# A change to a kernel

A Trainium2 kernel in Tile. Each change is traced through the code before it is run; then its result is given, and at the end why.

## The kernel

This version passes the check below. Lines that stand in the diff are not repeated here, as marked.

~~~python
from collections import defaultdict
from contextlib import ExitStack
import concourse.bass as bass
import concourse.tile as tile
from concourse import mybir
from concourse.masks import make_identity
from concourse._compat import with_exitstack
F32 = mybir.dt.float32
I32 = mybir.dt.int32
AF = mybir.ActivationFunctionType
ALU = mybir.AluOpType
AX = mybir.AxisListType
PSUM = bass.MemoryType.PSUM
DRAM = bass.MemoryType.DRAM
@with_exitstack
def kernel_body(
    ctx: ExitStack,
    tc: tile.TileContext,
    x: bass.AP,
    src: bass.AP,
    mask: bass.AP,
    wqT: bass.AP,
    bq: bass.AP,
    wkT: bass.AP,
    bk: bass.AP,
    wvT: bass.AP,
    bv: bass.AP,
    lut: bass.AP,
    gate_idxT: bass.AP,
    up_idxT: bass.AP,
    down_idxT: bass.AP,
    out: bass.AP,
):
    nc = tc.nc
    P = 128
    B, C, T = x.shape
    HEADS, D = 16, 16
    LUT = lut.shape[0]
    INTER = gate_idxT.shape[1]
    NEG = 1.0e6
    EPS = 1e-5
    QK = 0.25
    NCH = T // P
    NCC = C // P
    NK = B * NCC
# ... lines 46 to 63 stand in the diff
    nc.vector.memset(eps, EPS)
    lut_b = cpool.tile([P, LUT], F32, tag="lut", name="lut_b")
    lut_x = cpool.tile([P, LUT // 2], I32, tag="lutx", name="lut_x")
    wg = wpool.tile([P, NH, INTER], F32, tag="wg", name="wg")
    wu = wpool.tile([P, NH, INTER], F32, tag="wu", name="wu")
    x2_d = [dpool.tile([P, T], F32, tag=f"x2_{k}", name=f"x2_{k}") for k in range(NK)]
    def row_stats(pool, mv, xt, name):
        st = pool.tile([P, 6], F32, tag="bn", name=f"bn_{name}")
        nc.vector.bn_stats(st, xt)
        nc.vector.bn_aggr(mv, st)
    def row_rstd(mv, rstd, nmr):
        nc.scalar.activation(rstd, mv[:, :, 1], AF.Sqrt, bias=eps)
        nc.vector.reciprocal(rstd, rstd)
        nc.vector.scalar_tensor_tensor(nmr, mv[:, :, 0], -1.0, rstd, ALU.mult, ALU.mult)
    lut_i = lut_b.bitcast(I32)
    def look_up(pool, dst, it, name):
        rows, n = it.shape
        v = nc.vector
        def new(tag):
            return pool.tile([P, n], I32, tag=tag, name=f"{tag}_{name}")[:rows]
        m, ops = [], []
        def low():
            m.append(new("b0"))
            v.tensor_scalar(m[0], it, 31, 31, ALU.logical_shift_left, ALU.arith_shift_right)
        def bit(i):
            m.append(new(f"b{i}"))
            v.tensor_scalar(m[i], it, 1 << i, None, ALU.bitwise_and)
        ops.append(low)
        for i in range(1, 4):
            ops.append(lambda i=i: bit(i))
        d = dst.bitcast(I32)
        got = {}
        def leaf(k, to):
            a, c = lut_x[:rows, k : k + 1], lut_i[:rows, 2 * k : 2 * k + 1]
            v.tensor_scalar(to, m[0], a, c, ALU.bitwise_and, ALU.bitwise_xor)
            got[k] = to
        def join(level, k, k2):
            v.copy_predicated(got[k], m[level], got[k2])
        ops.append(lambda: leaf(0, d))
        ops.append(lambda: leaf(1, new("ta")))
        ops.append(lambda: join(1, 0, 1))
        ops.append(lambda: leaf(2, new("tb")))
        ops.append(lambda: leaf(3, new("ta")))
        ops.append(lambda: join(1, 2, 3))
        ops.append(lambda: join(2, 0, 2))
        ops.append(lambda: leaf(4, new("tb")))
        ops.append(lambda: leaf(5, new("ta")))
        ops.append(lambda: join(1, 4, 5))
        ops.append(lambda: leaf(6, new("tc")))
        ops.append(lambda: leaf(7, new("ta")))
        ops.append(lambda: join(1, 6, 7))
        ops.append(lambda: join(2, 4, 6))
        ops.append(lambda: join(3, 0, 4))
        return ops
    xTs = {}
    def load_x2(pool, n, t):
        xt = pool.tile([P, T], F32, tag="x2", name=f"x2_{n}_{t}", bufs=4)
        nc.sync.dma_start(xt, x2_d[4 * n + t])
        return xt
    def prep_stats(pool, n):
        mv = pool.tile([P, 4, 2], F32, tag="mv", name=f"mv_{n}")
        rstd = pool.tile([P, 4], F32, tag="rs", name=f"rs_{n}")
        nmr = pool.tile([P, 4], F32, tag="nr", name=f"nr_{n}")
        xts = [load_x2(pool, n, t) for t in range(4)]
        for t in range(4):
            row_stats(pool, mv[:, t, :], xts[t], f"f{n}_{t}")
        row_rstd(mv, rstd, nmr)
        xTs[n] = xpool.tile([P, NH, 4 * P], F32, tag="xT", name=f"xT_{n}")
        xns = {}
        def norm(t):
            xns[t] = pool.tile([P, T], F32, tag="xn2", name=f"xn2_{n}_{t}", bufs=2)
            nc.vector.tensor_scalar(
# ... lines 136 to 142 stand in the diff
                    pt[:, h * P : (h + 1) * P], xn[:, h * P : (h + 1) * P], ident
                )
            nc.scalar.copy(
                xTs[n][:, :, t * P : (t + 1) * P], pt.rearrange("p (h r) -> p h r", r=P)
            )
        return norm, turn
    with ExitStack() as att:
        ac = att.enter_context(tc.tile_pool(name="att_const", bufs=1))
        p1 = att.enter_context(tc.tile_pool(name="att1", bufs=1))
        p2 = att.enter_context(tc.tile_pool(name="att2", bufs=2))
        pp = att.enter_context(tc.tile_pool(name="att_p", bufs=3))
        lp = att.enter_context(tc.tile_pool(name="lookup", bufs=1))
# ... lines 155 to 168 stand in the diff
        nmr1 = ac.tile([P, NK], F32, tag="nmr1", name="nmr1")
# ... lines 170 to 195 stand in the diff
        def norm1(b, eng):
            xn = inp[b][1]
            for o in range(NCC):
                i = b * NCC + o
                eng.tensor_scalar(
# ... lines 201 to 589 stand in the diff
    ("ctx_2048", False),
    ("mask_Bx1x2048_fk1", False),
    ("L0_xattn_Wq", True),
    ("L0_xattn_bq", False),
    ("L0_xattn_Wk", True),
    ("L0_xattn_bk", False),
    ("L0_xattn_Wv", True),
    ("L0_xattn_bv", False),
    ("L0_ffn_lut", False),
    ("L0_ffn_gate_idx", True),
    ("L0_ffn_up_idx", True),
    ("L0_ffn_down_idx", True),
]
_OUTS = [((16, 256, 512), "float32")]
def kernel(**inputs):
    import numpy as _np
    import concourse.bacc as _bacc
    import concourse.tile as _tile
    from concourse import mybir as _mybir
    from concourse.bass_utils import run_bass_kernel_spmd as _run
    nc = _bacc.Bacc("TRN2", target_bir_lowering=False, num_devices=1)
    arrays, args = {}, []
    for name, turned in _INS:
        a = _np.asarray(inputs[name])
        a = _np.ascontiguousarray(a.T if turned else a)
        arrays[f"in_{name}_dram"] = a
        args.append(
            nc.dram_tensor(
                f"in_{name}_dram", a.shape, _mybir.dt.from_np(a.dtype), kind="ExternalInput"
            ).ap()
        )
    for i, (shape, dtype) in enumerate(_OUTS):
        dt = _mybir.dt.from_np(_np.dtype(dtype))
        args.append(nc.dram_tensor(f"out_{i}_dram", shape, dt, kind="ExternalOutput").ap())
    with _tile.TileContext(nc) as tc:
        kernel_body(tc, *args)
    r = _run(nc, [arrays], core_ids=[0])
    return r.results[0]["out_0_dram"]
~~~

## The check

Each version is built for the chip and then run in the instruction-level simulator with its race detector on. The run must end, and the outputs must be finite and agree with the reference within bounds. A version can fail by a data race, a semaphore race, a deadlock, NaN or inf, wrong values, a read of memory that it has not written, or a refusal by the build. The simulator fills memory that was never written with NaN and refuses most reads of bytes that still belong to an earlier tile. Tile gives a tile its slot at its first write; tiles of one tag take their slots in the order in which the code first writes them, while other ready work may be reordered; a deadlock over slots is found when the kernel is built.

## Change 1, to the kernel above

~~~diff
--- before.py
+++ after.py
@@ -46,18 +46,17 @@
     NU = 2 * NK
     NH = T // P
     NO = (INTER + P - 1) // P
-    AHEAD = 14
-    NSTEP = 8 * NU
+    AHEAD = 7
+    NSTEP = NCH * NU
     PIECE = INTER // 4
     ctx.enter_context(tc.manual_schedule())
     cpool = ctx.enter_context(tc.tile_pool(name="const", bufs=1))
     wpool = ctx.enter_context(tc.tile_pool(name="ffnw", bufs=1))
     rpool = ctx.enter_context(tc.tile_pool(name="res", bufs=2))
-    xpool = ctx.enter_context(tc.tile_pool(name="xT", bufs=2))
+    xpool = ctx.enter_context(tc.tile_pool(name="xT", bufs=3))
     dpool = ctx.enter_context(tc.tile_pool(name="dram", bufs=1, space=DRAM))
-    ps_sc = ctx.enter_context(tc.tile_pool(name="ps_sc", bufs=6, space=PSUM))
-    ps_pv = ctx.enter_context(tc.tile_pool(name="ps_pv", bufs=1, space=PSUM))
-    ps_m = ctx.enter_context(tc.tile_pool(name="ps_m", bufs=1, space=PSUM))
+    ps_a = ctx.enter_context(tc.tile_pool(name="ps_a", bufs=2, space=PSUM))
+    ps_b = ctx.enter_context(tc.tile_pool(name="ps_b", bufs=4, space=PSUM))
     ident = cpool.tile([P, P], F32, tag="ident", name="ident")
     make_identity(nc, ident)
     eps = cpool.tile([P, 1], F32, tag="eps", name="eps")
@@ -136,7 +135,7 @@
                 xns[t], xts[t], rstd[:, t : t + 1], nmr[:, t : t + 1], ALU.mult, ALU.add
             )
         def turn(t):
-            pt = ps_m.tile([P, 512], F32, tag="m", name=f"pt_{n}_{t}")
+            pt = ps_b.tile([P, 512], F32, tag="b", name=f"pt_{n}_{t}")
             xn = xns.pop(t)
             for h in range(NH):
                 nc.tensor.transpose(
@@ -155,14 +154,14 @@
         wq = ac.tile([P, NCC, C], F32, tag="wq", name="wq")
         wk = ac.tile([P, NCC, C], F32, tag="wk", name="wk")
         wv = ac.tile([P, NCC, C], F32, tag="wv", name="wv")
-        bqc = ac.tile([P, NCC], F32, tag="bqc", name="bqc")
-        bkc = ac.tile([P, NCC], F32, tag="bkc", name="bkc")
         bvb = ac.tile([P, C], F32, tag="bvb", name="bvb")
-        mrow = ac.tile([B * NCH, P], F32, tag="mrow", name="mrow")
-        mcol = ac.tile([P, B * NCH], F32, tag="mcol", name="mcol")
+        rows = ac.tile([B * NCH + 2 * NCC, P], F32, tag="rows", name="rows")
+        cols = ac.tile([P, B * NCH + 2 * NCC], F32, tag="cols", name="cols")
+        bqc = cols[:, B * NCH : B * NCH + NCC]
+        bkc = cols[:, B * NCH + NCC : B * NCH + 2 * NCC]
         mrows = ac.tile([P, T], F32, tag="mrows", name="mrows")
         mq16, mk16 = mrows[0:B], mrows[32 : 32 + B]
-        zeros, ones = mrows[64:65], mrows[96:97]
+        zeros, ones = mrows[64:80], mrows[96:104]
         mcomp = ac.tile([P, B, 32], F32, tag="mcomp", name="mcomp")
         mv1 = ac.tile([P, NK, 2], F32, tag="mv1", name="mv1")
         rstd1 = ac.tile([P, NK], F32, tag="rstd1", name="rstd1")
@@ -170,26 +169,24 @@
         qps = [ac.tile([P, T], F32, tag=f"qp{i}", name=f"qp{i}") for i in range(4)]
         kps = [ac.tile([P, T], F32, tag=f"kp{i}", name=f"kp{i}") for i in range(4)]
         vas = [ac.tile([P, NCH, HEADS, 32], F32, tag=f"va{i}", name=f"va{i}") for i in range(2)]
-        def four(row):
-            return row.rearrange("p (o t) -> p o t", o=1).to_broadcast([1, 4, T])
-        def x_of(b):
-            return x[b].rearrange("(o p) t -> p o t", p=P)
-        def load_xs(b):
-            xs = p2.tile([P, NCC, T], F32, tag="xs", name=f"xs_{b}", bufs=2)
-            nc.sync.dma_start(xs, x_of(b))
-            return xs
-        def stats1(b, xs):
+        qds = [dpool.tile([8, 32, T], F32, tag=f"qd{i}", name=f"qd{i}") for i in range(2)]
+        kds = [dpool.tile([8, 32, T], F32, tag=f"kd{i}", name=f"kd{i}") for i in range(2)]
+        def eight(row):
+            return row.rearrange("p (o t) -> p o t", o=1).to_broadcast([1, 8, T])
+        def stats1(b):
             for o in range(NCC):
-                row_stats(p2, mv1[:, b * NCC + o, :], xs[:, o, :], f"a{b}_{o}")
+                xs = rpool.tile([P, T], F32, tag="x2", name=f"xs_{b}_{o}", bufs=4)
+                nc.sync.dma_start(xs, x[b, o * P : (o + 1) * P, :])
+                row_stats(p2, mv1[:, b * NCC + o, :], xs, f"a{b}_{o}")
         def rstd1_of(lo, hi):
             at = slice(lo * NCC, hi * NCC)
             row_rstd(mv1[:, at, :], rstd1[:, at], nmr1[:, at])
         inp = {}
         def load_b(b):
+            xn = p2.tile([P, NCC, T], F32, tag="xn", name=f"xn_{b}")
+            nc.sync.dma_start(xn, x[b].rearrange("(o p) t -> p o t", p=P))
             cx = p2.tile([P, NCC, T], F32, tag="ctx", name=f"ctx_{b}")
             nc.sync.dma_start(cx, src[b].rearrange("(o p) t -> p o t", p=P))
-            xn = p2.tile([P, NCC, T], F32, tag="xn", name=f"xn_{b}")
-            nc.sync.dma_start(xn, x_of(b))
             mb = p2.tile([P, T], F32, tag="mb", name=f"mb_{b}")
             nc.sync.dma_start(mb, mask[b, 0].partition_broadcast(P))
             inp[b] = (cx, xn, mb)
@@ -201,389 +198,374 @@
                     xn[:, o, :], xn[:, o, :], rstd1[:, i : i + 1], nmr1[:, i : i + 1],
                     ALU.mult, ALU.add,
                 )
+        nc.gpsimd.memset(zeros, 0.0)
+        nc.gpsimd.memset(ones, 1.0)
+        nc.gpsimd.dma_start(
+            rows[0 : B * NCH], mask.rearrange("b o (c p) -> (b o c) p", p=P)
+        )
+        for i, w in enumerate((bq, bk)):
+            at = B * NCH + NCC * i
+            nc.gpsimd.dma_start(rows[at : at + NCC], w.rearrange("(o p) -> o p", p=P))
+        nc.gpsimd.dma_start(mq16, mask[:, 0, :])
+        nc.gpsimd.dma_start(mk16, mask[:, 0, :])
         load_b(0)
-        nc.scalar.dma_start(wk, wkT.rearrange("(o p) n -> p o n", p=P))
-        nc.scalar.dma_start(wq, wqT.rearrange("(o p) n -> p o n", p=P))
-        nc.scalar.dma_start(bqc, bq.rearrange("(o p) -> p o", p=P))
-        nc.scalar.dma_start(bkc, bk.rearrange("(o p) -> p o", p=P))
-        nc.scalar.dma_start(mq16, mask[:, 0, :])
-        nc.scalar.dma_start(mk16, mask[:, 0, :])
-        nc.scalar.dma_start(mrow, mask.rearrange("b o (c p) -> (b o c) p", p=P))
-        nc.scalar.dma_start(wv, wvT.rearrange("(o p) n -> p o n", p=P))
-        nc.scalar.dma_start(bvb, bv.partition_broadcast(P))
-        nc.scalar.dma_start(lut_b, lut.partition_broadcast(P))
+        nc.sync.dma_start(wk, wkT.rearrange("(o p) n -> p o n", p=P))
+        nc.sync.dma_start(wq, wqT.rearrange("(o p) n -> p o n", p=P))
+        for i in range(2):
+            for d in (qds[i], kds[i]):
+                nc.sync.dma_start(
+                    d[:, 16:32, :].rearrange("h r t -> r h t"),
+                    zeros.rearrange("r (o t) -> r o t", o=1).to_broadcast([16, 8, T]),
+                )
+            nc.sync.dma_start(kds[i][:, 17, :], ones)
+        nc.sync.dma_start(wv, wvT.rearrange("(o p) n -> p o n", p=P))
+        nc.sync.dma_start(bvb, bv.partition_broadcast(P))
+        nc.sync.dma_start(lut_b, lut.partition_broadcast(P))
+        for t in vas:
+            nc.gpsimd.memset(t, 1.0)
         for h in range(8):
             nc.gpsimd.dma_start(
                 mcomp[16 * h : 16 * (h + 1)], mask[:, 0, :].rearrange("b (a f) -> a b f", f=32)
             )
-        nc.gpsimd.memset(zeros, 0.0)
-        nc.gpsimd.memset(ones, 1.0)
-        for t in kps + qps:
-            nc.gpsimd.memset(t, 0.0)
-        for t in kps:
-            nc.gpsimd.dma_start(t[17 : P : 32, :], four(ones))
-        for t in vas:
-            nc.gpsimd.memset(t, 1.0)
-        stats1(0, inp[0][1])
+        for o in range(NCC):
+            row_stats(p2, mv1[:, o, :], inp[0][1][:, o, :], f"a0_{o}")
         rstd1_of(0, 1)
         norm1(0, nc.vector)
-        nc.vector.tensor_scalar(bqc, bqc, QK, None, ALU.mult)
         nc.vector.tensor_scalar(mq16, mq16, NEG, None, ALU.mult)
         nc.vector.tensor_scalar(mk16, mk16, -1.0, None, ALU.add)
-        even, odd = lut_i.rearrange("p (k two) -> p two k", two=2)[:, 0], lut_i.rearrange(
-            "p (k two) -> p two k", two=2
-        )[:, 1]
-        nc.vector.tensor_tensor(lut_x, even, odd, ALU.bitwise_xor)
-        pm = ps_m.tile([P, 512], F32, tag="m", name="pmcol")
-        nc.tensor.transpose(pm[:, : B * NCH], mrow, ident[: B * NCH, : B * NCH])
-        nc.scalar.copy(mcol, pm[:, : B * NCH])
-        nat, mbank = {}, {}
-        def project(k, which, o):
+        pc = ps_b.tile([P, 512], F32, tag="b", name="pcols")
+        n = B * NCH + 2 * NCC
+        nc.tensor.transpose(pc[:, :n], rows, ident[:n, :n])
+        nc.vector.tensor_copy(cols, pc[:, :n])
+        nc.vector.tensor_scalar(bqc, bqc, QK, None, ALU.mult)
+        def lut_diff():
+            pairs = lut_i.rearrange("p (k two) -> p two k", two=2)
+            nc.vector.tensor_tensor(lut_x, pairs[:, 0], pairs[:, 1], ALU.bitwise_xor)
+        nat = {}
+        def project(k, which):
             b, oc = divmod(k, NCC)
             cx, xn, mb = inp[b]
             w, src_t = (wk, cx) if which == "k" else (wq, xn)
-            if o == 0:
-                mbank[0] = ps_m.tile([P, 512], F32, tag="m", name=f"p{which}_{k}")
-            nc.tensor.matmul(
-                mbank[0], w[:, o, oc * P : (oc + 1) * P], src_t[:, o, :],
-                start=(o == 0), stop=(o == NCC - 1),
-            )
-            if o == NCC - 1:
-                t = p1.tile([P, T], F32, tag=f"nat{which}", name=f"nat{which}_{k}")
-                if which == "k":
-                    nc.scalar.activation(t, mbank[0], AF.Identity, bias=bkc[:, oc : oc + 1])
-                else:
-                    nc.scalar.activation(
-                        t, mbank[0], AF.Identity, bias=bqc[:, oc : oc + 1], scale=QK
-                    )
-                nc.gpsimd.tensor_tensor(t, t, mb, ALU.mult)
-                nat[which, k] = t
-        def spread(k, e):
+            ps = ps_b.tile([P, 512], F32, tag="b", name=f"p{which}_{k}")
+            for o in range(NCC):
+                nc.tensor.matmul(
+                    ps, w[:, o, oc * P : (oc + 1) * P], src_t[:, o, :],
+                    start=(o == 0), stop=(o == NCC - 1),
+                )
+            t = p1.tile([P, T], F32, tag=f"nat{which}", name=f"nat{which}_{k}")
+            if which == "k":
+                nc.scalar.activation(t, ps, AF.Identity, bias=bkc[:, oc : oc + 1])
+            else:
+                nc.scalar.activation(t, ps, AF.Identity, bias=bqc[:, oc : oc + 1], scale=QK)
+            nc.gpsimd.tensor_tensor(t, t, mb, ALU.mult)
+            nat[which, k] = t
+        def send(k, which):
+            b = k // NCC
+            d, m16 = (kds, mk16) if which == "k" else (qds, mq16)
+            nc.sync.dma_start(d[k % 2][:, 16, :], eight(m16[b : b + 1]))
+            nc.sync.dma_start(d[k % 2][:, 0:16, :], nat.pop((which, k)))
+        def fetch(k, e):
             i = 2 * (k % 2) + e
-            b = k // NCC
-            for which, tiles, m16 in (("k", kps, mk16), ("q", qps, mq16)):
-                f = nat[which, k]
-                for j in range(4):
-                    at = 32 * j + 16 * e
-                    nc.sync.dma_start(tiles[i][32 * j : 32 * j + 16, :], f[at : at + 16, :])
-                nc.sync.dma_start(tiles[i][16 : P : 32, :], four(m16[b : b + 1]))
-                if e == 1:
-                    nat.pop((which, k))
-            nc.sync.dma_start(qps[i][17 : P : 32, :], four(zeros))
+            for d, tiles in ((kds, kps), (qds, qps)):
+                nc.sync.dma_start(tiles[i], d[k % 2].rearrange("(j e) r t -> e j r t", e=2)[e])
         def project_v(k, i):
             b, half = divmod(k, 2)
             cx = inp[b][0]
             c = 2 * half + i
-            if i == 0:
-                mbank[0] = ps_m.tile([P, 512], F32, tag="m", name=f"pv_{b}_{half}")
-            ps = mbank[0]
+            ps = ps_b.tile([P, 512], F32, tag="b", name=f"pv_{b}_{c}")
             for o in range(NCC):
                 nc.tensor.matmul(
-                    ps[:, i * C : (i + 1) * C], cx[:, o, c * P : (c + 1) * P], wv[:, o, :],
+                    ps[:, :C], cx[:, o, c * P : (c + 1) * P], wv[:, o, :],
                     start=(o == 0), stop=(o == NCC - 1),
                 )
-            if i == 1:
-                vt = p1.tile([P, 2, C], F32, tag="vt", name=f"vt_{b}_{half}")
-                nc.scalar.copy(vt, ps.rearrange("p (c n) -> p c n", n=C))
-                va = vas[b % 2]
-                for cc in range(2):
-                    nc.gpsimd.tensor_tensor(vt[:, cc], vt[:, cc], bvb, ALU.add)
-                for cc in range(2):
-                    c = 2 * half + cc
-                    m = mcol[:, b * NCH + c : b * NCH + c + 1]
-                    v4 = vt[:, cc].rearrange("p (h e d) -> p e h d", e=2, d=D)
-                    a4 = va[:, c].rearrange("p (h e) d -> p e h d", e=2)
-                    for e in range(2):
-                        nc.gpsimd.tensor_scalar(
-                            a4[:, e, :, 16 * e : 16 * e + 16], v4[:, e], m, None, ALU.mult
+            vt = p2.tile([P, C], F32, tag="vt", name=f"vt_{b}_{c}")
+            nc.scalar.copy(vt, ps[:, :C])
+            nc.gpsimd.tensor_tensor(vt, vt, bvb, ALU.add)
+            v4 = vt.rearrange("p (h e d) -> p e h d", e=2, d=D)
+            a4 = vas[b % 2][:, c].rearrange("p (h e) d -> p e h d", e=2)
+            m = cols[:, b * NCH + c : b * NCH + c + 1]
+            for e in range(2):
+                nc.gpsimd.tensor_scalar(
+                    a4[:, e, :, 16 * e : 16 * e + 16], v4[:, e], m, None, ALU.mult
+                )
+        nms, pts, us = {}, {}, {}
+        def scores(sa, sb):
+            ua, ca = divmod(sa, NCH) if sa is not None else (None, None)
+            ub, cb = divmod(sb, NCH) if sb is not None else (None, None)
+            if ca == 0:
+                nms[ua] = p2.tile([P, 4, NCH], F32, tag="nm", name=f"nm_{ua}")
+            if sb is not None:
+                pts[sb] = pp.tile([P, 4, T], F32, tag="pt", name=f"pt_{ub}_{cb}")
+            pairs = []
+            for half in range(2):
+                pa = None
+                pbs = {}
+                if sa is not None:
+                    pa = ps_a.tile([P, 2, 512], F32, tag="a", name=f"pa_{ua}_{ca}_{half}")
+                for jj in range(2):
+                    if sa is not None:
+                        j = 2 * half + jj
+                        at = slice(32 * j, 32 * j + 32)
+                        nc.tensor.matmul(
+                            pa[:, jj, :], qps[ua % 4][at, ca * P : (ca + 1) * P],
+                            kps[ua % 4][at, :], start=True, stop=True,
                         )
-        nms, pts, accs, us = {}, {}, {}, {}
-        def quad(a, p):
-            prods = []
-            half = p % 2 if a is None else a % 2
-            if a is not None:
-                u, r = divmod(a, 8)
-                c = r // 2
-                if r == 0:
-                    nms[u] = p2.tile([P, NCH, 4], F32, tag="nm", name=f"nm_{u}")
-                qp, kp = qps[u % 4], kps[u % 4]
-                for jj in range(2):
-                    j = 2 * half + jj
-                    prods.append((jj, "a", u, c, j, qp, kp))
-            if p is not None:
-                u, r = divmod(p, 8)
-                c = r // 2
-                qp, kp = qps[u % 4], kps[u % 4]
-                ph = 1 - (p % 2)
-                if r % 2 == 0:
-                    pts[u, c] = pp.tile([P, 4, T], F32, tag="pt", name=f"pt_{u}_{c}")
-                for jj in range(2):
-                    prods.append((jj, "b", u, c, 2 * ph + jj, qp, kp))
-            prods.sort(key=lambda w: (w[0], w[1]))
-            made = []
-            for jj, kind, u, c, j, qp, kp in prods:
-                ps = ps_sc.tile([P, 512], F32, tag="sc", name=f"p{kind}_{u}_{c}_{j}")
-                w, m = (qp, kp) if kind == "a" else (kp, qp)
-                r = 32 * j
-                nc.tensor.matmul(
-                    ps, w[r : r + 32, c * P : (c + 1) * P], m[r : r + 32, :],
-                    start=True, stop=True,
-                )
-                made.append((kind, u, c, j, ps))
-            for kind, u, c, j, ps in made:
-                if kind == "a":
+                    if sb is not None:
+                        j = 2 * (1 - half) + jj
+                        at = slice(32 * j, 32 * j + 32)
+                        pb = ps_b.tile([P, 512], F32, tag="b", name=f"pb_{ub}_{cb}_{j}")
+                        nc.tensor.matmul(
+                            pb, kps[ub % 4][at, cb * P : (cb + 1) * P],
+                            qps[ub % 4][at, :], start=True, stop=True,
+                        )
+                        pbs[j] = pb
+                pairs.append((half, pa, pbs))
+            for half, pa, pbs in pairs:
+                if pa is not None:
                     nc.vector.tensor_reduce(
-                        nms[u][:, c, j : j + 1], ps, AX.X, ALU.max, negate=True
+                        nms[ua][:, 2 * half : 2 * half + 2, ca], pa, AX.X, ALU.max, negate=True
                     )
-                else:
-                    nc.scalar.activation(pts[u, c][:, j, :], ps, AF.Exp)
+                for j, pb in pbs.items():
+                    nc.scalar.activation(pts[sb][:, j, :], pb, AF.Exp)
         def turn_max(u):
-            ps = ps_m.tile([P, 512], F32, tag="m", name=f"pmx_{u}")
-            nm = nms.pop(u).rearrange("p c j -> p (c j)")
+            ps = ps_b.tile([P, 512], F32, tag="b", name=f"pmx_{u}")
+            nm = nms.pop(u).rearrange("p j c -> p (j c)")
             nc.tensor.transpose(ps[: 4 * NCH, :P], nm, ident)
             mx = p2.tile([4 * NCH, P], F32, tag="mx", name=f"mx_{u}")
             nc.scalar.copy(mx, ps[: 4 * NCH, :P])
-            for c in range(NCH):
-                nc.sync.dma_start(
-                    qps[u % 4][17 : P : 32, c * P : (c + 1) * P], mx[4 * c : 4 * c + 4, :]
-                )
-        def apply_v(u, c):
+            nc.sync.dma_start(
+                qps[u % 4][17 : P : 32, :].rearrange("j (c t) -> j c t", t=P), mx
+            )
+        def apply_v(u, half):
             k, e = divmod(u, 2)
             b, oc = divmod(k, NCC)
-            va = vas[b % 2]
-            if c == 0:
-                accs[u] = ps_pv.tile([P, 512], F32, tag="pv", name=f"pv_{u}")
-            pt = pts.pop((u, c))
-            for j in range(4):
-                nc.tensor.matmul(
-                    accs[u][32 * j : 32 * j + 32, :], va[:, c, 8 * oc + 2 * j + e, :], pt[:, j, :],
-                    start=(c == 0), stop=(c == NCH - 1),
-                )
-            if c == NCH - 1:
-                us[u] = rpool.tile([P, T], F32, tag=f"us{e}", name=f"us_{u}")
-                nc.scalar.copy(us[u], accs.pop(u))
+            ps = ps_b.tile([P, 512], F32, tag="b", name=f"pv_{u}_{half}")
+            for i in range(2):
+                c = 2 * half + i
+                pt = pts.pop(NCH * u + c)
+                for j in range(4):
+                    nc.tensor.matmul(
+                        ps[32 * j : 32 * j + 32, :], vas[b % 2][:, c, 8 * oc + 2 * j + e, :],
+                        pt[:, j, :], start=(i == 0), stop=(i == 1),
+                    )
+            us[u, half] = rpool.tile([P, T], F32, tag=f"us{half}", name=f"us_{u}_{half}")
+            nc.scalar.copy(us[u, half], ps)
         dens, rbs = {}, {}
+        def add_halves(u):
+            a, b = us[u, 0], us.pop((u, 1))
+            nc.gpsimd.tensor_tensor(a, a, b, ALU.add)
         def take_sums(k, e):
             if e == 0:
-                dens[k] = rpool.tile([P, 32], F32, tag="den", name=f"den_{k}")
-            for j in range(4):
-                d = dens[k][32 * j + 16 * e : 32 * j + 16 * e + 16, :]
-                at = 32 * j + 16 * (1 - e)
-                s = us[2 * k + e][at : at + 1, :]
-                nc.sync.dma_start(d, s.rearrange("p (a f) -> p a f", f=32))
+                dens[k] = p2.tile([P, 32], F32, tag="den", name=f"den_{k}")
+            s = us[2 * k + e, 0][16 * (1 - e) : P : 32, :]
+            nc.sync.dma_start(
+                dens[k][64 * e : 64 * e + 64, :], s.rearrange("j (a f) -> j a f", f=32)
+            )
         def merge(k):
-            b = us.pop(2 * k + 1)
+            a, b = us[2 * k, 0], us.pop((2 * k + 1, 0))
             for j in range(4):
                 at = slice(32 * j + 16, 32 * j + 32)
-                nc.sync.dma_start(us[2 * k][at, :], b[at, :])
+                nc.sync.dma_start(a[at, :], b[at, :])
         def invert(k):
             d = dens[k]
             nc.vector.reciprocal(d, d)
             nc.vector.tensor_tensor(d, d, mcomp[:, k // NCC, :], ALU.mult)
         def send_sums(k):
-            dd = dpool.tile([8, T], F32, tag=f"dd{k % 2}", name=f"dd_{k}")
-            nc.sync.dma_start(dd.rearrange("h (a f) -> (h a) f", f=32), dens.pop(k))
-            rbs[k] = dd
+            d = dens.pop(k)
+            rd = dpool.tile([8, T], F32, tag=f"rd{k % 2}", name=f"rd_{k}")
+            for e in range(2):
+                nc.sync.dma_start(
+                    rd.rearrange("(j e) t -> e j t", e=2)[e], d[64 * e : 64 * e + 64, :]
+                )
+            rbs[k] = rd
         def spread_sums(k):
-            rb = rpool.tile([P, T], F32, tag="rb", name=f"rb_{k}")
+            rb = rpool.tile([P, T], F32, tag="rb", name=f"rb_{k}", bufs=1)
             nc.sync.dma_start(
-                rb,
-                rbs[k].rearrange("h (o t) -> h o t", o=1).to_broadcast([8, 16, T]),
+                rb, rbs[k].rearrange("h (o t) -> h o t", o=1).to_broadcast([8, 16, T])
             )
             b, oc = divmod(k, NCC)
-            xr = rpool.tile([P, T], F32, tag="xr", name=f"xr_{k}")
+            xr = rpool.tile([P, T], F32, tag="xr", name=f"xr_{k}", bufs=1)
             nc.sync.dma_start(xr, x[b, oc * P : (oc + 1) * P, :])
             rbs[k] = (rb, xr)
         def finish_rows(k):
             rb, xr = rbs.pop(k)
-            u = us.pop(2 * k)
+            u = us.pop((2 * k, 0))
             nc.gpsimd.tensor_tensor(u, u, rb, ALU.mult)
             nc.gpsimd.tensor_tensor(u, u, xr, ALU.add)
             nc.sync.dma_start(x2_d[k], u)
-        lumps, after = {}, defaultdict(list)
+        lumps, after = defaultdict(list), defaultdict(list)
+        for u in range(NU):
+            lumps[4 * u + 2].append(lambda u=u: apply_v(u, 0))
+            lumps[4 * u + 4].append(lambda u=u: apply_v(u, 1))
+            after[4 * u + 5].append(lambda u=u: add_halves(u))
         for k in range(NK):
-            t = 16 * k
-            for i, s in enumerate((t - 31, t - 29)):
-                lumps[s] = lambda k=k, i=i: project(k, "k", i)
-            for i, s in enumerate((t - 25, t - 23)):
-                lumps[s] = lambda k=k, i=i: project(k, "q", i)
-            for i, s in enumerate((t - 19, t - 17)):
-                lumps[s] = lambda k=k, i=i: project_v(k, i)
-            lumps[t - 5] = lambda k=k: turn_max(2 * k)
-            lumps[t + 5] = lambda k=k: turn_max(2 * k + 1)
-            after[t - 21].append(lambda k=k: spread(k, 0))
-            after[t - 16].append(lambda k=k: spread(k, 1))
-            after[t + 10].append(lambda k=k: take_sums(k, 0))
-            after[t + 18].append(lambda k=k: (take_sums(k, 1), merge(k)))
-            after[t + 21].append(lambda k=k: invert(k))
-            after[t + 22].append(lambda k=k: send_sums(k))
-            after[t + 24].append(lambda k=k: spread_sums(k))
-            after[t + 27].append(lambda k=k: finish_rows(k))
+            t = 8 * k
+            lumps[t - 17].append(lambda k=k: project(k, "k"))
+            lumps[t - 13].append(lambda k=k: project(k, "q"))
+            lumps[t - 15].append(lambda k=k: project_v(k, 0))
+            lumps[t - 11].append(lambda k=k: project_v(k, 1))
+            lumps[t - 3].append(lambda k=k: turn_max(2 * k))
+            lumps[t + 1].append(lambda k=k: turn_max(2 * k + 1))
+            after[t - 15].append(lambda k=k: send(k, "k"))
+            after[t - 12].append(lambda k=k: send(k, "q"))
+            after[t - 10].append(lambda k=k: fetch(k, 0))
+            after[t - 8].append(lambda k=k: fetch(k, 1))
+            after[t + 6].append(lambda k=k: take_sums(k, 0))
+            after[t + 10].append(lambda k=k: (take_sums(k, 1), merge(k)))
+            after[t + 12].append(lambda k=k: invert(k))
+            after[t + 13].append(lambda k=k: send_sums(k))
+            after[t + 14].append(lambda k=k: spread_sums(k))
+            after[t + 16].append(lambda k=k: finish_rows(k))
         for b in range(1, B):
-            after[max(-33, 32 * b - 52)].append(lambda b=b: load_b(b))
-            after[32 * b - 40].append(lambda b=b: norm1(b, nc.gpsimd))
-        xss = {}
-        for n, b in enumerate(range(1, B)):
-            s = -31 + 2 * n if b < 4 else 8 * (b - 4)
-            after[s - 4].append(lambda b=b: xss.update({b: load_xs(b)}))
-            after[s].append(lambda b=b: stats1(b, xss.pop(b)))
+            after[16 * b - 26].append(lambda b=b: load_b(b))
+            after[16 * b - 19].append(lambda b=b: norm1(b, nc.gpsimd))
+            after[-14 + b if b < 4 else 4 * (b - 4)].append(lambda b=b: stats1(b))
         for lo, hi in ((1, 4), (4, 10), (10, B)):
-            s = -26 if lo == 1 else 8 * (hi - 4) - 6
+            s = -10 if lo == 1 else 4 * (hi - 4) - 3
             after[s].append(lambda lo=lo, hi=hi: rstd1_of(lo, hi))
+        after[-10].append(lut_diff)
         pieces = [
             (w, idx, h, k)
             for k in range(4)
             for w, idx in ((wg, gate_idxT), (wu, up_idxT))
             for h in range(NH)
         ]
-        def load_piece(i):
+        EARLY = 24
+        its = {}
+        def load_piece(pool, i):
             w, idx, h, k = pieces[i]
-            it = lp.tile([P, PIECE], I32, tag="idx", name=f"idx_{i}", bufs=2)
+            it = pool.tile([P, PIECE], I32, tag="idx", name=f"idx_{i}", bufs=2)
             nc.sync.dma_start(it, idx[h * P : (h + 1) * P, k * PIECE : (k + 1) * PIECE])
-            return it
-        its = {}
-        def piece_ops(i):
-            w, idx, h, k = pieces[i]
-            return look_up(lp, w[:, h, k * PIECE : (k + 1) * PIECE], its[i], f"{i}")
-        def next_piece(i):
-            if i + 1 < len(pieces):
-                its[i + 1] = load_piece(i + 1)
-        queue = []
-        state = {"piece": 0, "ops": []}
-        def fill_step(credit):
-            spent = state.get("over", 0.0)
-            while spent < credit:
-                if not state["ops"]:
-                    i = state["piece"]
-                    if i >= len(pieces):
-                        break
-                    if i not in its:
-                        its[i] = load_piece(i)
-                    state["ops"] = piece_ops(i)
-                    next_piece(i)
-                    state["piece"] = i + 1
-                state["ops"].pop(0)()
-                spent += LOOKUP_US
-            state["over"] = spent - credit
-        LOOKUP_US = 0.33
-        its[0] = load_piece(0)
-        first = min(after)
-        last_event = max(after)
-        total_steps = NSTEP + 2
+            its[i] = it
+        def lookups(pool, lo, hi):
+            load_piece(pool, lo)
+            for i in range(lo, hi):
+                w, idx, h, k = pieces[i]
+                ops = look_up(pool, w[:, h, k * PIECE : (k + 1) * PIECE], its.pop(i), f"{i}")
+                if i + 1 < hi:
+                    load_piece(pool, i + 1)
+                for op in ops:
+                    op()
+                    yield
+        early = lookups(lp, 0, EARLY)
         blocks = {}
-        for s in range(first, total_steps):
-            a = s + AHEAD
-            a = a if 0 <= a < NSTEP else None
-            p = s if 0 <= s < NSTEP else None
-            if a is not None or p is not None:
-                quad(a, p)
-            if s >= 2 and s % 2 == 0:
-                u, r = divmod(s - 2, 8)
-                if u < NU:
-                    apply_v(u, r // 2)
-            if s in lumps:
-                lumps.pop(s)()
+        for s in range(min(min(after), min(lumps)), NSTEP + 2):
+            sa = s + AHEAD if 0 <= s + AHEAD < NSTEP else None
+            sb = s if 0 <= s < NSTEP else None
+            if sa is not None or sb is not None:
+                scores(sa, sb)
+            for fn in lumps.pop(s, ()):
+                fn()
             for fn in after.pop(s, ()):
                 fn()
-            if s >= -14:
-                fill_step(0.39)
-            if s in (NSTEP - 34, NSTEP - 18):
-                n = (s - NSTEP + 34) // 16
+            if s >= -AHEAD:
+                for _ in range(2 if s % 8 else 1):
+                    next(early, None)
+            if s in (NSTEP - 17, NSTEP - 9):
+                n = (s - NSTEP + 17) // 8
                 blocks[n] = prep_stats(rpool, n)
-            if NSTEP - 32 <= s < NSTEP:
-                n, t2 = divmod(s - NSTEP + 32, 16)
-                if t2 in (0, 6, 8, 12):
-                    blocks[n][0]((0, 6, 8, 12).index(t2))
-                if t2 in (1, 7, 9, 13):
-                    blocks[n][1]((1, 7, 9, 13).index(t2))
+            if s >= NSTEP - 16:
+                n, t2 = divmod(s - NSTEP + 16, 8)
+                if n < 2:
+                    if t2 % 2 == 0:
+                        blocks[n][0](t2 // 2)
+                    else:
+                        blocks[n][1](t2 // 2)
+        for s in sorted(lumps):
+            for fn in lumps[s]:
+                fn()
         for s in sorted(after):
             for fn in after[s]:
                 fn()
-        fill_step(1e9)
+        for _ in early:
+            pass
     with ExitStack() as ffn:
         wd_pool = ffn.enter_context(tc.tile_pool(name="wd", bufs=1))
         lp = ffn.enter_context(tc.tile_pool(name="lookup2", bufs=1))
         f1 = ffn.enter_context(tc.tile_pool(name="ffn1", bufs=1))
-        f2 = ffn.enter_context(tc.tile_pool(name="ffn2", bufs=2))
         wd = wd_pool.tile([P, NO, T], F32, tag="wd", name="wd")
         nblocks = NK // 4
+        FIRST = 3
         def rows_of(o):
             return min(P, INTER - o * P)
-        dops, dits = [], {}
-        def load_d(o):
-            it = lp.tile([P, T], I32, tag="idxd", name=f"idx_d{o}", bufs=2)
-            rows = rows_of(o)
-            nc.sync.dma_start(it[:rows], down_idxT[o * P : o * P + rows, :])
-            dits[o] = it[:rows]
-        load_d(0)
-        left = {"o": 0}
-        def fill_d(n):
-            for _ in range(n):
-                if not dops:
-                    o = left["o"]
-                    if o >= NO:
-                        return
-                    dops.extend(look_up(lp, wd[: rows_of(o), o, :], dits[o], f"d{o}"))
-                    if o + 1 < NO:
-                        load_d(o + 1)
-                    left["o"] = o + 1
-                dops.pop(0)()
-        hts = {}
-        def gate_up(n, between=None):
-            xT = xTs.pop(n)
-            hts[n] = []
+        def lookups_d():
             for o in range(NO):
                 rows = rows_of(o)
-                at = slice(o * P, o * P + rows)
-                pg = ps_sc.tile([P, 512], F32, tag="sc", name=f"pg_{n}_{o}")
-                pu = ps_sc.tile([P, 512], F32, tag="sc", name=f"pu_{n}_{o}")
-                for ps, w in ((pg, wg), (pu, wu)):
-                    for h in range(NH):
-                        nc.tensor.matmul(
-                            ps[:rows], w[:, h, at], xT[:, h, :],
-                            start=(h == 0), stop=(h == NH - 1),
-                        )
-                sg = f2.tile([P, 4 * P], F32, tag="sg", name=f"sg_{n}_{o}")
-                nc.scalar.activation(sg[:rows], pg[:rows], AF.Silu)
-                ht = f1.tile([P, 4 * P], F32, tag="ht", name=f"ht_{n}_{o}", bufs=2 * NO + 2)
-                nc.vector.tensor_tensor(ht[:rows], sg[:rows], pu[:rows], ALU.mult)
-                hts[n].append((ht, rows))
-                if between is not None:
-                    between(o)
-        def down(n, between=None):
+                it = lp.tile([P, T], I32, tag="idx", name=f"idx_d{o}", bufs=2)
+                nc.sync.dma_start(it[:rows], down_idxT[o * P : o * P + rows, :])
+                for op in look_up(lp, wd[:rows, o, :], it[:rows], f"d{o}"):
+                    op()
+                    yield
+        hts = {n: [] for n in range(nblocks)}
+        def gate_up(n, o):
+            rows = rows_of(o)
+            at = slice(o * P, o * P + rows)
+            ps = ps_a.tile([P, 2, 512], F32, tag="a", name=f"pgu_{n}_{o}")
+            for i, w in enumerate((wg, wu)):
+                for h in range(NH):
+                    nc.tensor.matmul(
+                        ps[:rows, i, :], w[:, h, at], xTs[n][:, h, :],
+                        start=(h == 0), stop=(h == NH - 1),
+                    )
+            sg = rpool.tile([P, 4 * P], F32, tag="us0", name=f"sg_{n}_{o}")
+            nc.scalar.activation(sg[:rows], ps[:rows, 0, :], AF.Silu)
+            ht = f1.tile([P, 4 * P], F32, tag="ht", name=f"ht_{n}_{o}", bufs=FIRST * NO + 2)
+            nc.vector.tensor_tensor(ht[:rows], sg[:rows], ps[:rows, 1, :], ALU.mult)
+            hts[n].append((ht, rows))
+        def down(n):
             hs = hts.pop(n)
-            xrs = [load_x2(f2, n, t) for t in range(4)]
+            xrs = [load_x2(rpool, n, t) for t in range(4)]
             for t in range(4):
-                po = ps_sc.tile([P, 512], F32, tag="sc", name=f"po_{n}_{t}")
+                po = ps_b.tile([P, 512], F32, tag="b", name=f"po_{n}_{t}")
                 for o, (ht, rows) in enumerate(hs):
                     nc.tensor.matmul(
                         po, ht[:rows, t * P : (t + 1) * P], wd[:rows, o, :],
                         start=(o == 0), stop=(o == NO - 1),
                     )
-                ob = f2.tile([P, T], F32, tag="ob", name=f"ob_{n}_{t}", bufs=3)
+                ob = rpool.tile([P, T], F32, tag="us1", name=f"ob_{n}_{t}")
                 nc.vector.tensor_tensor(ob, po, xrs[t], ALU.add)
                 b, o = divmod(4 * n + t, NCC)
                 nc.sync.dma_start(out[b, o * P : (o + 1) * P, :], ob)
         def preparing(n):
-            if n >= nblocks:
-                return None
             fn = {}
-            def between(o):
-                if o == 1:
+            def at(i):
+                if n >= nblocks:
+                    return
+                if i == 0:
                     fn["norm"], fn["turn"] = prep_stats(rpool, n)
-                if o in (2, 4, 6, 8):
-                    fn["norm"](o // 2 - 1)
-                if o in (3, 5, 7, 9):
-                    fn["turn"](o // 2 - 1)
-            return between
-        gate_up(0, lambda o: fill_d(10))
-        prep2 = preparing(2)
-        gate_up(1, lambda o: (fill_d(10), prep2(o)))
-        fill_d(1000)
-        down(0)
-        down(1)
-        for n in range(2, nblocks):
-            gate_up(n, preparing(n + 1))
+                elif 1 <= i <= 8:
+                    fn["turn" if i % 2 == 0 else "norm"]((i - 1) // 2)
+            return at
+        late = lookups(lp, EARLY, len(pieces))
+        late_d = lookups_d()
+        def fill(n):
+            for _ in range(n):
+                if next(late, 1) == 1:
+                    next(late_d, None)
+        prep = preparing(2)
+        for i in range(9):
+            prep(i)
+        for o in range(NO):
+            for n in range(FIRST):
+                gate_up(n, o)
+                fill(11)
+        for _ in late:
+            pass
+        for _ in late_d:
+            pass
+        for n in range(FIRST):
+            xTs.pop(n)
+        prep = preparing(FIRST)
+        for n in range(FIRST):
+            down(n)
+            for i in range(3 * n, 3 * n + 3):
+                prep(i)
+        for n in range(FIRST, nblocks):
+            prep = preparing(n + 1)
+            for o in range(NO):
+                gate_up(n, o)
+                prep(o)
+            xTs.pop(n)
             down(n)
 _INS = [
     ("x", False),
~~~

### Trace

1. Hunks in order.
- Hunk 1: `AHEAD` 7, `NSTEP = NCH * NU`, `xT` bufs 3; PSUM becomes `ps_a` (2 slots of two banks) and `ps_b` (4 slots of one bank).
- Hunk 2: `turn` uses tag `b`.
- Hunk 3: `rows`/`cols` replace `mrow`, `mcol`, `bqc`, `bkc`; `zeros` is partitions 64:80, `ones` 96:104.
- Hunk 4: DRAM tiles `qds`, `kds`; `stats1` loads into `rpool` tag `x2`.
- Hunk 5: prologue, `send`/`fetch`, `scores`, split `apply_v`, new `den` layout, new schedule, lookups as generators with `EARLY = 24`, FFN interleaved with `fill(11)`.

2. Constants and space. B=16, C=256, T=512 give NCH=4, NCC=2, NK=32, NU=64, NH=4, NSTEP=256. PSUM holds 2×2 + 4 = 8 banks, the full count. INTER is not printed, so the SBUF total cannot be formed; visible growth is 8 KiB for the third `xT` slot and NO more `ht` slots of 2 KiB, against the removal of `xs` (8 KiB) and `f2`.

3. Prologue. `rows` is [68,128]: rows 0:64 from the mask, 64:66 from `bq`, 66:68 from `bk`, all written before the transpose. `cols` is written whole by `tensor_copy(cols, pc[:, :n])` before `bqc` is scaled. Rows 16:32 of `qds`/`kds` are zeroed, `kds[i][:, 17, :]` gets `ones`, and `send` writes rows 0:16 and 16, so `fetch` reads 32 written rows per head. Group j of tile e is head 2j+e, as in the old `spread`.

4. Attention order for unit u. The first max-side product is at s = 4u−7, the last at 4u−4. For u=2k, `fetch(k, 0)` is at t−10, first use t−7, `turn_max` at t−3, first Exp-side product at t. For u=2k+1: fetch t−8, use t−3 to t, `turn_max` t+1, Exp side t+4. The tile `kps[i]` is fetched again at t+6 (e=0, last read t+3) and t+8 (e=1, last read t+7). `nm` is now `(j c)`, and the destination `j c t` walks the 16 rows of `mx` in that order.

5. Slots. `pt` has 3 slots: pts[0], pts[1], pts[2] are written at s=0,1,2, `apply_v(0, 0)` at s=2 frees two, pts[3] and pts[4] follow, and `apply_v(0, 1)` at s=4 frees two more; three are live at most. `us0`: units 2k and 2k+1 are written at t+2 and t+6; unit 2k+2 at t+10 finds both slots held, since `merge(k)` comes in `after[t + 10]` and reads both, and `finish_rows(k)` at t+16 releases unit 2k. Does the ScalarE copy at t+10 wait for ever? It needs unit 2k+1 freed by `merge(k)`, which needs `add_halves(2k+1)` at t+9 only, so it can be met. The copy at t+14 (unit 2k+3) needs unit 2k freed by `finish_rows(k)`, issued at t+16.

6. Step 5 rests on where `us0` lives: `rpool` has `bufs=2` and the tile call gives no `bufs`. At t+14 the live tiles are unit 2k (until t+16) and unit 2k+2, so the copy blocks ScalarE until `finish_rows(k)` and its store end. That chain needs `invert(k)` (VectorE, t+12), `send_sums`, `spread_sums` (t+14) and every instruction queued ahead of them. On the sync queue before t+16 stand `take_sums(k+1, 0)` at t+14, needing `add_halves(2k+2)` at t+13 and the copy at t+12, both earlier; `send(k+3... )` and `fetch`.

7. Those queue neighbours need numbers. With t' = t+24 (k+3): `project_v(k+3, 1)` at t+13, `send(k+3, "q")` at t+12, `fetch(k+3, 0)` at t+14, `fetch(k+3, 1)` at t+16. With t'' = t+32: `project(k+4, "k")` is at t+15. It issues `nc.scalar.activation(t, ps, ...)` on ScalarE and then `nc.gpsimd.tensor_tensor(t, t, mb, ALU.mult)` on GpSimd, both at step t+15.

8. The cycle. The Trainium skill, page "PSUM — Partial Sum Buffer", states that the ScalarE, VectorE and GpSimd queues are strict FIFO. In code order under `tc.manual_schedule()`:
- ScalarE: `nc.scalar.copy(us[u, half], ps)` for unit 2k+3 at step 4(2k+3)+2 = t+14 waits for a `us0` slot.
- The slot belongs to unit 2k, released after the two GpSimd operations and the store of `finish_rows(k)` at t+16.
- GpSimd: the mask multiply of `project(k+4, "k")` at t+15 stands ahead of them and waits for its activation.
- That activation stands behind the blocked copy on ScalarE.

The other slot, unit 2k+2, is released only by `finish_rows(k+1)` at t+24. For k=0: units 0, 1 written at s=2, 6; unit 2 at s=10 takes the slot of unit 1; unit 3 at s=14 needs the slot of unit 0, freed at s=16; `project(4, "k")` is at 32−17 = 15. The passing code used tags `us{e}`, which kept even units two deep and odd units apart; tags `us{half}` put all half-0 tiles in one pair of slots. Independently of GpSimd, `fetch(3, 1)` at s=16 on the sync queue waits for the reads of `kps[3]` by unit 3 at s=15, whose `b` slots are freed by Exp instructions queued behind the blocked copy; `after[16]` lists `finish_rows(0)` first, so this second path does not add a cycle.

9. Could reordering open it? Ready work may be reordered, which would let `finish_rows(0)` pass the multiply on GpSimd, as its inputs are all issued by s=14. How far `manual_schedule` permits this is not printed. The same question arises at s=10: the copy of unit 2 waits on `merge(0)`, issued later in code on the sync queue, behind DMAs whose producers all precede s=10 or run on other engines, which resolves. In strict code order the cycle at s=14 stands.

10. Remaining places. `den` rows are (e, j, a), `rd` row 2j+e gets `d[64e+16j...]`, and `mcomp` repeats every 16 partitions, so the mask still lines up. `rstd1_of(4, 10)` at s=21 follows `stats1(9)` at 20 and precedes `norm1(4)` at 45. `load_b(1)` at −10 precedes `norm1(1)` at −3, with `rstd1_of(1, 4)` at −10 after `stats1(3)` at −11. `lut_diff` at −10 precedes the first lookup at −7.

11. FFN. Pieces 24 to 31 cover columns from 3·INTER/4 on and cost 8×19 = 152 operations; `fill(11)` three times per o gives 33, so they end during o=4. Column 3·INTER/4 is first read at chunk about 0.75·NO, and `preparing` uses indices to 9 in the passing code, so NO ≥ 10 and that chunk is 7 or later. `x2` slots in `down(n)` with `prep(0)` are taken in turn and freed by earlier work.

12. Weighing. No wrong value or unwritten read was found. The `us0` shortage at s=14 forms a cycle through ScalarE and GpSimd in code order, and a deadlock over slots is found at build. An SBUF refusal is possible but cannot be summed. The forecast is a deadlock, with a pass possible if GpSimd work is reordered.

Verdict before the run: it deadlocks (chance of passing: 22 in 100).

### Result

The version deadlocked.

~~~text
DeadlockException: Deadlock detected!
Tile us_3_0_1005 (needed by I-1006, InstTensorCopy from kernel.py::352) is waiting for a slot of tag 'us0' of pool 'res' (bufs=2); all of that tag's slots are held by us_0_0_524, us_2_0_840.
Tile pb_3_3_1_1032 (needed by I-1033, InstMatmult from kernel.py::317) is waiting for a slot of tag 'b' of pool 'ps_b' (bufs=4); all of that tag's slots are held by pb_3_3_0_1029, pb_3_3_2_1022, pb_3_3_3_1025, pv_3_0_996.
If the tiles on a line above must be live at the same time, raise bufs= for their tag or give some of them another tag.
  line 606, in kernel: with _tile.TileContext(nc) as tc:
~~~

## Trying a fix

Step 8 found it: `us_3_0` waits while `us_0_0` and `us_2_0` hold both `us0` slots; three are needed. Step 11 missed the same slip: `down(1)` loads `x2` ahead of three norms of block 3 that free those slots, so those norms must precede it.

~~~diff
--- before.py
+++ after.py
@@ -349,5 +349,7 @@
                         pt[:, j, :], start=(i == 0), stop=(i == 1),
                     )
-            us[u, half] = rpool.tile([P, T], F32, tag=f"us{half}", name=f"us_{u}_{half}")
+            us[u, half] = rpool.tile(
+                [P, T], F32, tag=f"us{half}", name=f"us_{u}_{half}", bufs=3 - half
+            )
             nc.scalar.copy(us[u, half], ps)
         dens, rbs = {}, {}
@@ -508,5 +510,5 @@
                         start=(h == 0), stop=(h == NH - 1),
                     )
-            sg = rpool.tile([P, 4 * P], F32, tag="us0", name=f"sg_{n}_{o}")
+            sg = rpool.tile([P, 4 * P], F32, tag="us0", name=f"sg_{n}_{o}", bufs=3)
             nc.scalar.activation(sg[:rows], ps[:rows, 0, :], AF.Silu)
             ht = f1.tile([P, 4 * P], F32, tag="ht", name=f"ht_{n}_{o}", bufs=FIRST * NO + 2)
@@ -559,5 +561,5 @@
         for n in range(FIRST):
             down(n)
-            for i in range(3 * n, 3 * n + 3):
+            for i in range(9 if n == 0 else 0):
                 prep(i)
         for n in range(FIRST, nblocks):
~~~

With three `us0` slots, the holders at t+10, t+14 and t+18 never exceed three, and each reused slot is freed by earlier code. All block 3 norms now precede `down(1)`, so its `x2` loads wait on nothing later. The new slot adds 2 KiB per partition, and INTER is not printed, so a space refusal remains possible. A value fault hidden by the deadlock is the other risk; a pass is more likely. Chance of passing: 80 in 100.

The patched version passed the check.

The run confirms that three `us0` slots suffice; the patched version was not run on a chip. The patch cures the fault, for 2 KiB per partition. The `x2` hunk was not run alone, so its fault is unproven, and "must precede" is too strong: a tag of its own for the loads of `down` would also remove that wait, if its slots fit. Preparing block 3 is no longer spread over `down(1)` and `down(2)`.

## Why change 1 failed

The deciding rule comes from the message: tiles of one tag that are live together must fit its `bufs`, unless the awaited release can go ahead of the waiting write. The passing kernel's `us{e}` gave odd units their own slots; there, with t = 16k, an even unit written at t+8 was freed at t+27, before its slot was needed at t+40. The message's second line is a consequence: Exp reads stand behind the blocked copy.

On a chip. The build stops while the instructions are being ordered, so no program exists and nothing reaches a chip.

The trace in hindsight. Step 8 decided it, naming units 0, 2 and 3 as the message does. The result settles step 9: reordering did not open the cycle.

Step 5, "at t+9 only", is false: freeing unit 2k+1 also needs `take_sums(k, 1)`, and `merge(k)` follows `take_sums(k, 0)`. Step 5, "reads both", is also false: `nc.sync.dma_start(a[at, :], b[at, :])` reads unit 2k+1 and writes unit 2k.

Step 11, "freed by earlier work", is false. At `down(1)` in the failing version, three `x2` slots hold block 3 until `norm(1)`, `norm(2)` and `norm(3)`, all issued later. The loads share the one slot left, so the fourth waits for the third add, whose `ob` slot needs a store queued behind that load. This is likely a second deadlock, but no run showed it; the patched version issues those norms before `down(1)`.

Steps 2 and 11 lacked the unprinted INTER; step 11 inferred NO ≥ 10. Its "that chunk is 7 or later" does not follow from that: an INTER of 1156 gives NO = 10 and puts column 867 in chunk 6, which is still after the lookups end during o=4.

To carry over. When a change regroups tiles into tags, lowers a `bufs`, or moves the writes or uses of tiles, list the first write and last use of each tile of a tag in order and count the live tiles against `bufs`. Where a write waits for a release issued later, follow the releasing instructions back along their inputs and their engine queues to see whether one stands behind the waiting write.
